# A change to a kernel

A Trainium2 kernel in raw Bass for eight cores. Each change is traced through the code before it is run; then its result is given, and at the end why.

## The inputs

From the reference program:

~~~python
kernel_name = 'mk_seq_preln_d1_jaxref_1024_f5beac'
def setup_inputs(seed: int = 0):
    np.random.seed(seed)
    _w = jnp.asarray
    def _L0_attn_setup():
        import jax, jax.numpy as jnp
        import numpy as np
        HEADS = 16
        key = jax.random.key(seed)
        k0, k1, k2, k3 = jax.random.split(key, 4)
        B, S, E, D = (4, 2048, 1024, 64)
        return {'x': jax.random.normal(k0, (B, S, E), dtype=jnp.float32), 'Wq': jax.random.normal(k1, (E, D), dtype=jnp.float32) * E ** (-0.5), 'Wk': jax.random.normal(k2, (E, D), dtype=jnp.float32) * E ** (-0.5), 'Wv': jax.random.normal(k3, (E, D), dtype=jnp.float32) * E ** (-0.5)}
    _L0_attn_in = _L0_attn_setup()
    def _L0_ffn_setup():
        import jax, jax.numpy as jnp
        import numpy as np
        DIM = 1024
        def _reference_tuple_inner(x, W_r, W_k, W_v, mu_r, mu_k):
            B, T, C = x.shape
            x_prev = jnp.concatenate([jnp.zeros((B, 1, C), x.dtype), x[:, :-1, :]], axis=1)
            xr = mu_r * x + (1.0 - mu_r) * x_prev
            xk = mu_k * x + (1.0 - mu_k) * x_prev
            r = jax.nn.sigmoid(jnp.einsum('btc,dc->btd', xr, W_r))
            k = jnp.einsum('btc,dc->btd', xk, W_k)
            k_act = jnp.square(jax.nn.relu(k))
            out = r * jnp.einsum('btc,dc->btd', k_act, W_v)
            new_state = x[:, -1, :]
            return (out, new_state)
        key = jax.random.key(seed)
        ks = jax.random.split(key, 6)
        B, T, C = (8, 2048, DIM)
        x = jax.random.normal(ks[0], (B, T, C), dtype=jnp.float32)
        s = 1.0 / np.sqrt(C)
        W_r = jax.random.uniform(ks[1], (C, C), jnp.float32, -s, s)
        W_k = jax.random.uniform(ks[2], (C, C), jnp.float32, -s, s)
        W_v = jax.random.uniform(ks[3], (C, C), jnp.float32, -s, s)
        mu_r = jax.random.uniform(ks[4], (C,), jnp.float32)
        mu_k = jax.random.uniform(ks[5], (C,), jnp.float32)
        return {'x': x, 'W_r': W_r, 'W_k': W_k, 'W_v': W_v, 'mu_r': mu_r, 'mu_k': mu_k}
    _L0_ffn_in = _L0_ffn_setup()
    _d = {
        "L0_attn_x": _L0_attn_in["x"],
        "L0_attn_Wq": _L0_attn_in["Wq"],
        "L0_attn_Wk": _L0_attn_in["Wk"],
        "L0_attn_Wv": _L0_attn_in["Wv"],
        "L0_ffn_W_r": _L0_ffn_in["W_r"],
        "L0_ffn_W_k": _L0_ffn_in["W_k"],
        "L0_ffn_W_v": _L0_ffn_in["W_v"],
        "L0_ffn_mu_r": _L0_ffn_in["mu_r"],
        "L0_ffn_mu_k": _L0_ffn_in["mu_k"],
    }
    _x0 = _d["L0_attn_x"]
    _d["L0_attn_x"] = jax.random.normal(jax.random.fold_in(jax.random.key(seed), 1), (4, 4096, 1024), dtype=_x0.dtype)
    del _x0
    return _d
~~~

## The kernel

This version passes the check below. Parts that the changes do not touch are left out, as marked.

~~~python
import numpy as np
from contextlib import ExitStack
import concourse.bass as bass
import concourse.mybir as mybir
from concourse.bass_utils import run_bass_kernel_spmd
F32 = mybir.dt.float32
BF16 = mybir.dt.bfloat16
AF = mybir.ActivationFunctionType
ALU = mybir.AluOpType
AX = mybir.AxisListType
S = 4096
C = 1024
D = 64
CT = 8
KT = 32
TT = 32
TOWN = 16
EPS = 1e-5
RC = 1.0 / C
# ... lines 20 to 27 stand in the diff
    for kt in range(4):
        for n in range(4):
            groups[n].append((kt, 512 * n, 512))
    for kt in range(4, 8):
        groups[1].append((kt, 0, 1024))
    for kt in range(8, 12):
        groups[2].append((kt, 0, 1024))
    for kt in range(4, 12):
        groups[3].append((kt, 1024, 1024))
    for kt in range(12, 16):
        for i0 in (0, 1024):
            groups[3].append((kt, i0, 1024))
    for kt in range(16, 20):
        for i0 in (0, 1024):
            groups[4].append((kt, i0, 1024))
    for kt in range(16):
        groups[5].append((kt, 2048, 1024))
    for kt in range(16):
        groups[7].append((kt, 3072, 1024))
    for kt in range(16, 20):
        for i0 in (2048, 3072):
            groups[7].append((kt, i0, 1024))
    for kt in range(20, 32):
# ... lines 51 to 53 left out
def build_program():
    nc = bass.Bass("TRN2", target_bir_lowering=False)
    x_in = nc.dram_tensor("x_in", [S, C], F32, kind="ExternalInput").ap()
    wqk_in = nc.dram_tensor("wqk_in", [128, 8 * 128], F32, kind="ExternalInput").ap()
    wv_in = nc.dram_tensor("wv_in", [128, 8 * D], F32, kind="ExternalInput").ap()
    wr_in = nc.dram_tensor("wr_in", [128, 8 * C], F32, kind="ExternalInput").ap()
    wk_in = nc.dram_tensor("wk_in", [128, 8 * C], F32, kind="ExternalInput").ap()
    wv2_in = nc.dram_tensor("wv2_in", [128, 8 * C], F32, kind="ExternalInput").ap()
# ... lines 62 to 64 left out
    idsw_in = nc.dram_tensor("idsw_in", [128, 256], F32, kind="ExternalInput").ap()
# ... lines 66 to 68 left out
    NU = len(units)
# ... lines 70 to 72 left out
    last_unit = {}
    halo_unit = {}
    ps_after = []
    cnt = 0
    for n, g in enumerate(groups):
        for u in g:
# ... lines 79 to 81 left out
            k_ = pieces.get(u[0], 0)
            ell_col.append(8 * u[0] + k_)
            pieces[u[0]] = k_ + 1
            last_unit[u[0]] = e_
            if u[1] == 3072:
                halo_unit[u[0]] = e_
            cnt += 2 if u[2] == 1024 else 1
# ... lines 89 to 99 stand in the diff
        onesf = e(nc.sbuf_tensor("onesf", [128, 128], F32))
        mhalf = e(nc.sbuf_tensor("mhalf", [128, 2], F32))
        dumb = e(nc.sbuf_tensor("dumb", [128, 4], F32))
        bnst = e(nc.sbuf_tensor("bnst", [128, 4, 12], F32))
        ag = e(nc.sbuf_tensor("ag", [128, TT, 2], F32))
        nmean = e(nc.sbuf_tensor("nmean", [128, TT], F32))
        vpe = e(nc.sbuf_tensor("vpe", [128, TT], F32))
# ... lines 107 to 117 stand in the diff
        negm = e(nc.sbuf_tensor("negm", [128, KT], F32))
        ellp = e(nc.sbuf_tensor("ellp", [128, KT * 8], F32))
        ell = e(nc.sbuf_tensor("ell", [128, KT], F32))
        rell = e(nc.sbuf_tensor("rell", [128, KT], F32))
        hx = e(nc.sbuf_tensor("hx", [128, 16], F32))
        hs = e(nc.sbuf_tensor("hs", [128, 8], F32))
        hz = e(nc.sbuf_tensor("hz", [128, 8], F32))
        junkL = e(nc.sbuf_tensor("junkL", [128, 3, 1024 + KT], BF16))
        vs = e(nc.sbuf_tensor("vs", [128, KT * D], BF16))
# ... lines 127 to 131 left out
        wqk_cm = [nc.sbuf_tensor("wqk", [128, 8, 128], BF16),
                  nc.sbuf_tensor("wv", [128, 8, D], BF16)]
        wqk, wv = opens(wqk_cm)
        closes(wqk_cm)
        xf_cm = [nc.sbuf_tensor("xf", [128, TOWN, D], F32)]
        xf, = [e(cm) for cm in xf_cm]
# ... lines 138 to 140 left out
        x1_cm = [nc.sbuf_tensor("x1", [128, TOWN, C], F32)]
        x1, = [e(cm) for cm in x1_cm]
# ... lines 143 to 147 left out
        r1b_cm = [nc.sbuf_tensor("wr", [128, 8, C], BF16),
                  nc.sbuf_tensor("wk", [128, 8, C], BF16),
                  nc.sbuf_tensor("wv2", [128, 8, C], BF16),
                  nc.sbuf_tensor("z1T", [128, 8, 1040], BF16)]
        wr, wk, wv2, z1T = [e(cm) for cm in r1b_cm]
# ... lines 153 to 155 left out
        r1c_cm = [nc.sbuf_tensor("xr", [128, 8, 512], BF16),
                  nc.sbuf_tensor("z1", [128, 2, C], BF16),
                  nc.sbuf_tensor("z1k", [128, C], BF16),
                  nc.sbuf_tensor("fill1", [128, 448], F32)]
        xr, z1, z1k, _f1 = [e(cm) for cm in r1c_cm]
        r2a_cm = [nc.sbuf_tensor("qk1", [128, S], BF16),
# ... lines 162 to 165 left out
                  nc.sbuf_tensor("v_sb", [128, 4, 2, 4, D], BF16)]
        qk1, qk2, Prot, junk, vT, v_sb = opens(r2a_cm)
        closes(r2a_cm)
        r2b_cm = [nc.sbuf_tensor("dxk", [128, 2, 8, 512], BF16),
                  nc.sbuf_tensor("rr", [128, 4, C], BF16),
                  nc.sbuf_tensor("ka", [128, 8, 512], BF16),
                  nc.sbuf_tensor("tmp", [128, C], F32),
# ... lines 173 to 180 stand in the diff
        closes(tx_cm)
        F.append(e(nc.psum_tensor("F2", [128, 1024], F32)))
        tb_cm = [nc.psum_tensor(f"tb{i}", [128, 8, 128], BF16) for i in range(2)]
        tb = opens(tb_cm)
        closes(tb_cm)
# ... lines 186 to 192 stand in the diff
        D_WV = sem("D_WV")
        D_C = sem("D_C")
        D_X = [sem(f"D_X{s}") for s in range(8)]
        D_ZT = [sem(f"D_ZT{s}") for s in range(8)]
        D_R = [sem(f"D_R{t}") for t in range(TOWN)]
        D_WR = sem("D_WR")
        D_WK = sem("D_WK")
        D_WV2 = sem("D_WV2")
        D_T2 = [sem(f"D_T2{i}") for i in range(2)]
# ... lines 202 to 217 left out
        P_MX = sem("P_MX")
        V_MX = sem("V_MX")
        P_S = sem("P_S")
# ... lines 221 to 238 stand in the diff
        V_XR = sem("V_XR")
        V_XK = sem("V_XK")
        P_R = sem("P_R")
# ... lines 242 to 248 left out
        P_H = sem("P_H")
        V_H = sem("V_H")
        G_H = sem("G_H")
        block = e(nc.Block())
        def own_p(kt):
            return P0[:, kt, :] if kt < 16 else Prot[:, kt % 4, :]
        zt_n = lambda i: 16 * ((i - NPT) // 8 + 1)
# ... lines 256 to 266 stand in the diff
            def load_x(i):
                if i >= 8:
                    sy.wait_ge(G_Z, i - 7)
                sy.dma_start(out=xst[:, i % 8, :],
                             in_=x_in[i * 128:(i + 1) * 128, :]).then_inc(D_X[i % 8], 16)
            def turn_z(i):
                sc = i // 8
                sy.wait_ge(G_Z, i + 1)
                if i % 8 == 0:
                    sy.wait_ge(P_QK, 2 * (sc - 2) + 2)
                    sy.wait_ge(P_V, 2 * (sc - 2) + 2)
                sy.dma_start_transpose(
# ... lines 279 to 285 left out
            load_x(25)
            for i in range(18, 24):
# ... lines 288 to 303 stand in the diff
                        s = x1_n(q + 1, j) - 1
                        t_ = LN2SEQ[s] if s < 16 else 3
                        c0 = 16 + 128 * (t_ % 8)
                        if s < 16:
# ... lines 308 to 314 stand in the diff
                            ).then_inc(D_T2[s % 2], 16)
                for j in range(4):
                    t_ = 4 * FBLK[q] + j
                    for h in range(2 if 4 * q + j == 15 else 1):
                        cs = slice(512 * h, 512 * h + 512) if 4 * q + j == 15 else slice(0, C)
                        sy.wait_ge(V_Y, 4 * q + j + 1 + h)
                        sy.dma_start(out=y_out[t_ * 128:(t_ + 1) * 128, cs],
                                     in_=x1[:, t_, cs]).then_inc(D_Y, 16)
            sy.wait_ge(D_Y, 16 * (TOWN + 1))
        @block.gpsimd
        def _(g):
            g.dma_start(out=idsw[:, :], in_=idsw_in).then_inc(D_ID, 16)
# ... lines 327 to 330 left out
            def scale(a, w, n):
                g.wait_ge(V_ST, 3 * (a + w))
                g.tensor_scalar(nmean[:, a:a + w], ag[:, a:a + w, 0], -1.0, None,
                                ALU.mult).then_inc(G_ST, 1)
                g.tensor_scalar(vpe[:, a:a + w], ag[:, a:a + w, 1], EPS, None,
                                ALU.add).then_inc(G_ST, 1)
                g.wait_ge(G_ST, 3 * n + 2)
                g.tensor_tensor(rstd[:, a:a + w], vpe[:, a:a + w],
                                bass.AP(mhalf, 0, [[2, 128], [0, w]]),
                                ALU.pow).then_inc(G_ST, 1)
                g.wait_ge(G_ST, 3 * n + 3)
            def apply(i):
                if NPT <= i - 8:
                    g.wait_ge(D_ZT[i % 8], zt_n(i - 8))
                elif i >= 8:
                    g.wait_ge(P_T, i - 7)
                g.tensor_scalar(zst[:, i % 8, :], xst[:, i % 8, :],
                                nmean[:, i:i + 1], rstd[:, i:i + 1],
                                ALU.add, ALU.mult).then_inc(G_Z, 1)
# ... lines 350 to 356 left out
            g.wait_ge(G_Z, TT)
            for i in range(TT - 8, TT):
# ... lines 359 to 368 stand in the diff
                g.tensor_tensor(fold[:, 0:512], x1[:, t_, 0:512], x1[:, t_, 512:1024],
                                ALU.add).then_inc(G_XF, 1)
                g.wait_ge(G_XF, n + 1)
                g.tensor_tensor(fold[:, 512:768], fold[:, 0:256], fold[:, 256:512],
                                ALU.add).then_inc(G_XF, 1)
                g.wait_ge(G_XF, n + 2)
                g.tensor_tensor(fold[:, 768:896], fold[:, 512:640], fold[:, 640:768],
                                ALU.add).then_inc(G_XF, 1)
# ... lines 377 to 391 stand in the diff
        @block.vector
        def _(v):
# ... lines 394 to 399 left out
            def stats_b(i):
                v.bn_stats(bnst[:, i % 4, 6:12], xst[:, i % 8, 512:1024]).then_inc(V_ST, 1)
                v.wait_ge(V_ST, 3 * i + 2)
                v.bn_aggr(ag[:, i, :], bnst[:, i % 4, :]).then_inc(V_ST, 1)
# ... lines 404 to 406 left out
            def t_evac(i):
                v.wait_ge(P_T, i + 1)
                v.tensor_copy(zT[:, i // 8, :, (i % 8) * 128:(i % 8 + 1) * 128],
                              tx[i % 2][:, :, :]).then_inc(V_T, 1)
            def qk_evac(n):
                v.wait_ge(P_QK, n + 1)
                v.tensor_copy(qk1[:, n * 512:(n + 1) * 512], tf[0][:, :]).then_inc(V_QK, 1)
            def sw_evac(n):
                v.wait_ge(P_SW, n + 1)
                v.tensor_copy(qk2[:, n * 512:(n + 1) * 512], tf[1][:, :]).then_inc(V_SW, 1)
            def v_evac(sc):
                v.wait_ge(P_V, 2 * sc + 2)
                v.tensor_copy(vT[:, sc % 2, :], tf[1][:, :]).then_inc(V_V, 1)
            def vt_evac(sc):
                v.wait_ge(P_VT, sc + 1)
                v.tensor_copy(v_sb[:, sc, :, :, :],
                              tb[1][:, 0:4, :].rearrange("p m (h d) -> p h m d", d=D)
                              ).then_inc(V_VT, 1)
            def mx(n):
                v.wait_ge(P_MX, n + 1)
                v.reduce_max(negm[:, 4 * n:4 * n + 4],
                             tf[0][:, :].rearrange("p (a b) -> p a b", b=128),
# ... lines 429 to 499 left out
            for kt in range(KT):
                v.wait_ge(A_EXP, last_unit[kt] + 1)
                v.reduce_sum(ell[:, kt:kt + 1], ellp[:, 8 * kt:8 * kt + pieces[kt]],
                             axis=AX.X).then_inc(V_VS, 1)
                v.wait_ge(V_VS, 3 * kt + 1)
                v.reciprocal(rell[:, kt:kt + 1], ell[:, kt:kt + 1]).then_inc(V_VS, 1)
# ... lines 506 to 513 stand in the diff
                v.wait_ge(G_XF, 4 * t_ + 4)
                v.tensor_tensor(
                    x1[:, t_, :], x1[:, t_, :],
                    bass.AP(out_tok, t_ * D, [[TOWN * D, 128], [0, 16], [1, D]]),
# ... lines 518 to 560 stand in the diff
            def mix_d(c0, w, o, q, n_d):
                v.tensor_tensor(dxk[:, q % 2, :, o:o + w], z1T[:, :, c0:c0 + w],
                                z1T[:, :, c0 - 1:c0 + w - 1], ALU.subtract).then_inc(V_D, 1)
                v.wait_ge(V_D, n_d)
            def mix_r(c0, w, o, q):
                for ct in range(CT):
# ... lines 567 to 573 stand in the diff
                for ct in range(CT):
# ... lines 575 to 599 stand in the diff
                    v.wait_ge(P_H, 3)
                    v.wait_ge(V_H, 3)
                    v.reduce_sum(hs[:, 0:2],
                                 tf[1][:, 0:16].rearrange("p (a b) -> p a b", b=8),
                                 axis=AX.X).then_inc(V_H, 1)
                    v.wait_ge(V_H, 4)
                    v.tensor_scalar(hs[:, 5:7], hs[:, 0:2], RC, None,
                                    ALU.mult).then_inc(V_H, 1)
                    v.wait_ge(V_H, 5)
                    v.tensor_tensor(hs[:, 2:3], hs[:, 5:6], hs[:, 5:6],
                                    ALU.mult).then_inc(V_H, 1)
                    v.wait_ge(V_H, 6)
# ... lines 612 to 617 stand in the diff
                    ln2_x1(6)
                    ln2_x1(7)
                    ln2_x1(8)
                    ln2_stats(2)
                    ln2_shift(2)
                if q == 1:
                    for s in range(9, 13):
                        ln2_x1(s)
                if q == 2:
                    for s in range(13, 16):
                        ln2_x1(s)
                    v.wait_ge(G_H, 1)
                    v.tensor_scalar(hz[:, :], hx[:, 0:8], hs[:, 5:6], hs[:, 4:5],
                                    ALU.subtract, ALU.mult).then_inc(V_H, 1)
                    v.wait_ge(V_H, 8)
                    v.tensor_scalar(z1T[:, :, 15], hz[:, :], hmask[:, 0:1], None,
                                    ALU.mult).then_inc(V_H, 1)
                    v.wait_ge(V_H, 9)
                if q < 3:
# ... lines 637 to 639 left out
                        v.wait_ge(P_K, 4 * q)
                    for h in range(2):
# ... lines 642 to 648 stand in the diff
                    t_ = 4 * FBLK[q] + j
                    v.wait_ge(P_F, 4 * q + j + 1)
# ... lines 651 to 653 left out
                    if 4 * q + j < 15:
                        v.tensor_tensor(tmp[:, :], F[(8 + j) % 3][:, :], rr[:, j, :],
                                        ALU.mult).then_inc(V_TMP, 1)
                        v.wait_ge(V_TMP, 4 * q + j + 1)
                        v.tensor_tensor(x1[:, t_, :], x1[:, t_, :], tmp[:, :],
                                        ALU.add).then_inc(V_Y, 1)
                    else:
                        for h in range(2):
                            cs = slice(512 * h, 512 * h + 512)
                            v.wait_ge(P_F, 16 + h)
                            v.tensor_tensor(tmp[:, cs], F[(8 + j) % 3][:, cs], rr[:, j, cs],
                                            ALU.mult).then_inc(V_TMP, 1)
# ... lines 666 to 680 stand in the diff
            swap = idsw[:, 128:256]
            def T(i):
# ... lines 683 to 685 left out
                elif i >= 2:
                    t.wait_ge(A_T, i - 1)
                for ct in range(CT):
                    ins = t.transpose(tx[i % 2][:, ct, :],
                                      zst[:, i % 8, ct * 128:(ct + 1) * 128], ident)
                ins.then_inc(P_T, 1)
            def QK(n):
# ... lines 693 to 696 left out
                elif n < 4:
# ... lines 698 to 703 left out
                for ct in range(CT):
                    ins = t.matmul(tf[0][:, :], wqk[:, ct, :],
                                   zT[:, (n // 2) % 2, ct, (n % 2) * 512:(n % 2 + 1) * 512],
                                   start=(ct == 0), stop=(ct == CT - 1),
                                   skip_group_check=True)
                ins.then_inc(P_QK, 1)
            def SW(n):
# ... lines 711 to 713 left out
                elif n:
                    t.wait_ge(V_VT, n // 2)
                t.matmul(tf[1][:, :], swap, qk1[:, n * 512:(n + 1) * 512],
                         start=True, stop=True, skip_group_check=True).then_inc(P_SW, 1)
            def MX(n):
# ... lines 719 to 723 left out
                for a in range(4):
                    kt = 4 * n + a
                    ins = t.matmul(tf[0][:, a * 128:(a + 1) * 128],
                                   kk[h, kt * 128:(kt + 1) * 128], qq[h, 0:512:4],
                                   start=True, stop=True, skip_group_check=True,
                                   tile_position=(64 if n else 0, 0))
                ins.then_inc(P_MX, 1)
            def VP(sc):
# ... lines 732 to 734 left out
                for ct in range(CT):
                    for h in range(2):
                        ins = t.matmul(tf[1][64 * h:64 * h + 64, :], wv[:, ct, :],
                                       zT[:, sc % 2, ct, h * 512:(h + 1) * 512],
                                       start=(ct == 0), stop=(ct == CT - 1),
                                       skip_group_check=True, tile_position=(0, 64 * h))
                        if ct == CT - 1:
                            ins.then_inc(P_V, 1)
            def VT(sc):
                t.wait_ge(V_V, sc + 1)
                for m in range(4):
                    ins = t.transpose(tb[1][:, m, :],
                                      vT[:, sc % 2, m * 128:(m + 1) * 128], ident)
                ins.then_inc(P_VT, 1)
            def fill(u_):
                kt, i0, w = units[u_]
                if u_ in g_first:
                    t.wait_ge(V_SW, g_first[u_] + 1)
                if u_ == NF2:
                    t.wait_ge(V_T, NPT - NA)
                if f_prev[u_] >= 0:
                    t.wait_ge(A_EXP, f_prev[u_] + 1)
                f = F[f_of[u_]]
                t.matmul(f[:, 0:512], qk2[0:64, kt * 128:(kt + 1) * 128],
                         qk1[0:64, i0:i0 + 512], start=True, stop=True,
                         skip_group_check=True, tile_position=(0, 0)).then_inc(P_S, 1)
                if w == 1024:
                    t.matmul(f[:, 512:1024], qk1[64:128, kt * 128:(kt + 1) * 128],
                             qk2[64:128, i0 + 512:i0 + 1024], start=True, stop=True,
# ... lines 764 to 776 stand in the diff
                for _ in range(n):
                    fill(begun)
                    begun += 1
# ... lines 780 to 849 left out
            MX(7)
            scores(1)
# ... lines 852 to 900 stand in the diff
                                       wr[:, ct, hh * 512:(hh + 1) * 512],
                                       start=(ct == 0), stop=(ct == CT - 1),
# ... lines 903 to 911 stand in the diff
                    t.wait_ge(A_RL, 4 * q + 1)
# ... lines 913 to 918 stand in the diff
                                       start=(ct == 0), stop=(ct == CT - 1),
                                       skip_group_check=True)
                ins.then_inc(P_K, 1)
            def V(q, j):
                if j == 0:
                    t.wait_ge(A_RL, 4 * q + 3)
                    t.wait_ge(A_KA, 4 * q + 4)
                    if q == 0:
                        t.wait_ge(D_WV2, 16)
# ... lines 928 to 934 left out
                for i in range(16):
                    dt, hh = (i % 8, i // 8) if last else (i // 2, i % 2)
                    ins = t.matmul(F[(8 + j) % 3][:, hh * 512:(hh + 1) * 512],
                                   ka[:, dt, j * 128:(j + 1) * 128],
                                   wv2[:, dt, hh * 512:(hh + 1) * 512],
                                   start=(dt == 0), stop=(dt == CT - 1),
# ... lines 941 to 948 stand in the diff
            for q in range(4):
                if q >= 1:
                    R(q, 0)
                    R(q, 1)
                    R(q, 2)
                for k_ in range(4):
# ... lines 955 to 972 stand in the diff
                if q == 0:
                    t.wait_ge(V_C, 2)
                    t.wait_ge(V_H, 3)
                    t.matmul(tf[1][:, 0:16], onesf[:, :], hx[:, :], start=True, stop=True,
                             skip_group_check=True).then_inc(P_H, 1)
        @block.scalar
        def _(sc):
            sc.wait_ge(V_C, 3)
            sc.activation(dumb[:, 1:2], dumb[:, 0:1], AF.Exp)
            def t_evac(i):
                sc.wait_ge(P_T, i + 1)
                sc.activation(zT[:, i // 8, :, (i % 8) * 128:(i % 8 + 1) * 128],
                              tx[i % 2][:, :, :], AF.Copy).then_inc(A_T, 1)
            def exps(u_):
                kt, i0, w = units[u_]
# ... lines 988 to 994 stand in the diff
                    dst = junk[:, u_ % 3, :]
                else:
                    dst = junkL[:, u_ % 3, 31 - kt:31 - kt + 1024]
                sc.wait_ge(P_S, ps_after[u_])
                sc.activation(dst, F[f_of[u_]][:, 0:w], AF.Exp, bias=negm[:, kt:kt + 1],
                              accum_out=ellp[:, ell_col[u_]:ell_col[u_] + 1]
                              ).then_inc(A_EXP, 1)
            for i in range(NA):
# ... lines 1003 to 1039 stand in the diff
                    sc.wait_ge(V_TMP, 4 * (q - 1) + j + 1)
                f = F[j % 3] if j < 3 else F[1]
                sc.activation(rr[:, j, :], f[:, :], AF.Sigmoid).then_inc(A_SIG, 1)
            def relu_sq(q, k_):
                sc.wait_ge(P_K, 4 * q + k_ + 1)
                sc.activation(rl[:, k_ % 2, :], F[k_ % 3][:, :], AF.Relu).then_inc(A_RL, 1)
                if q >= 1 and k_ == 0:
                    sc.wait_ge(P_F, 4 * q)
# ... lines 1048 to 1065 stand in the diff
            for q in range(4):
                if q >= 1:
                    sig(q, 0)
# ... lines 1069 to 1071 left out
                if nx:
                    ln2_apply(nx[0])
                relu_sq(q, 0)
                if nx:
                    ln2_apply(nx[1])
                relu_sq(q, 1)
                if nx:
                    ln2_apply(nx[2])
                relu_sq(q, 2)
                if nx and nx[3] < 16:
                    ln2_apply(nx[3])
# ... lines 1083 to 1085 left out
def kernel(L0_attn_x, L0_attn_Wq, L0_attn_Wk, L0_attn_Wv,
# ... lines 1087 to 1101 left out
    wr, wk, wv2 = rows(Wr.T), rows(Wkf.T), rows(Wvf.T)
    mu_sb = np.ascontiguousarray(
        np.concatenate([mur.reshape(8, 128).T, muk.reshape(8, 128).T], axis=1))
    ident = np.eye(128, dtype=np.float32)
# ... lines 1106 to 1130 left out
~~~

## The check

Each version is built for the chip and then run in the instruction-level simulator with its race detector on. The run must end, and the outputs must be finite and agree with the reference within bounds. A version can fail by a data race, a semaphore race, a deadlock, NaN or inf, wrong values, a read of memory that it has not written, or a refusal by the build. The simulator fills memory that was never written with NaN and refuses most reads of bytes that still belong to an earlier tile.

## Change 1, to the kernel above

~~~diff
--- before.py
+++ after.py
@@ -20,8 +20,10 @@
 NPT = 16
 NA = 8
 NF2 = 20
+NB = 64
 FBLK = [1, 2, 3, 0]
 LN2SEQ = [3] + list(range(4, 16)) + [0, 1, 2]
+LN2OUT = [4, 3, 5, 6, 7] + list(range(8, 16)) + [0, 1, 2]
 _PROGRAM_CACHE = {}
 def unit_order():
     groups = [[], [], [], [], [], [], [], []]
@@ -89,11 +91,22 @@
             ps_after.append(cnt)
     f_of = [u % 2 if u < NF2 else (u - NF2 + 2) % 3 for u in range(NU)]
     f_prev = [max([p for p in range(u) if f_of[p] == f_of[u]], default=-1) for u in range(NU)]
+    out_after = {}
+    out_pos = {}
+    for u in range(NB, NU):
+        ready = [k for k in range(KT) if k not in out_pos and last_unit[k] + 4 <= u]
+        if ready and (u - NB) % 2 == 0:
+            kt = min([k for k in ready if k >= 16], default=ready[0])
+            out_after[u] = kt
+            out_pos[kt] = len(out_pos)
+    for kt in range(KT):
+        if kt not in out_pos:
+            out_pos[kt] = len(out_pos)
+    out_seq = sorted(out_pos, key=out_pos.get)
     ctx = ExitStack()
     e = ctx.enter_context
     with ctx:
         idsw = e(nc.sbuf_tensor("idsw", [128, 256], BF16))
-        identf = e(nc.sbuf_tensor("identf", [128, 128], F32))
         mu = e(nc.sbuf_tensor("mu", [128, 16], F32))
         hmask = e(nc.sbuf_tensor("hmask", [128, 1], F32))
         xh = e(nc.sbuf_tensor("xh", [128, 8], F32))
@@ -107,11 +120,7 @@
         rstd = e(nc.sbuf_tensor("rstd", [128, TT], F32))
         so = e(nc.sbuf_tensor("so", [128, TOWN], F32))
         sp = e(nc.sbuf_tensor("sp", [128, TOWN], F32))
-        mo = e(nc.sbuf_tensor("mo", [128, TOWN], F32))
-        mean2 = e(nc.sbuf_tensor("mean2", [128, TOWN], F32))
         nmean2 = e(nc.sbuf_tensor("nmean2", [128, TOWN], F32))
-        sm2 = e(nc.sbuf_tensor("sm2", [128, TOWN], F32))
-        var2 = e(nc.sbuf_tensor("var2", [128, TOWN], F32))
         vpe2 = e(nc.sbuf_tensor("vpe2", [128, TOWN], F32))
         rstd2 = e(nc.sbuf_tensor("rstd2", [128, TOWN], F32))
         nmr2 = e(nc.sbuf_tensor("nmr2", [128, TOWN], F32))
@@ -173,8 +182,8 @@
                   nc.sbuf_tensor("out_tok", [128, TOWN, D], F32),
                   nc.sbuf_tensor("rl", [128, 2, 1024], BF16)]
         dxk, rr, ka, tmp, out_tok, rl = [e(cm) for cm in r2b_cm]
-        outT = tmp
         w8 = tmp[:, 0:512].rearrange("p (a d) -> p a d", d=D)
+        od8 = tmp[:, 512:1024].rearrange("p (a d) -> p a d", d=D)
         F = [e(nc.psum_tensor(f"F{i}", [128, 1024], F32)) for i in range(2)]
         tx_cm = [nc.psum_tensor(f"tx{i}", [128, 8, 128], BF16) for i in range(2)]
         tx = opens(tx_cm)
@@ -186,7 +195,7 @@
         tf_cm = [nc.psum_tensor(f"tf{i}", [128, 512], F32) for i in range(2)]
         tf = opens(tf_cm)
         closes(tf_cm)
-        acc = e(nc.psum_tensor("acc", [128, 1024], F32))
+        acc = e(nc.psum_tensor("acc", [128, TOWN, D], F32))
         sem = lambda name: e(nc.semaphore(name))
         D_ID = sem("D_ID")
         D_WQK = sem("D_WQK")
@@ -221,18 +230,17 @@
         A_EXP = sem("A_EXP")
         V_VS = sem("V_VS")
         P_O = sem("P_O")
-        A_OT = sem("A_OT")
-        V_OT = sem("V_OT")
-        P_OTT = sem("P_OTT")
         A_TOK = sem("A_TOK")
         G_XF = sem("G_XF")
         V_X1 = sem("V_X1")
+        G_X1 = sem("G_X1")
         V_ST2 = sem("V_ST2")
         R_ST2 = sem("R_ST2")
         V_NM = sem("V_NM")
         A_SD = sem("A_SD")
         A_Z1 = sem("A_Z1")
         P_T2 = sem("P_T2")
+        V_T2 = sem("V_T2")
         A_T2 = sem("A_T2")
         G_C0 = sem("G_C0")
         V_D = sem("V_D")
@@ -256,11 +264,14 @@
         def vkt(kt):
             return v_sb[:, kt // 8, (kt // 4) % 2, kt % 4, :]
         c_blk = lambda q: 16 + 512 * (FBLK[q] % 2)
-        xr_n = lambda q, j: min(j + 1, 3) if q == 0 else 2 * q + 2 + j // 2
+        xr_n = lambda q, j: 8 + j if q == 0 else 2 * q + 10 + j // 2
+        xk_n = lambda q: 8 + q
         LN2GRP = [(3, 8), (8, 16), (0, 3)]
         ln2_grp = lambda t_: 0 if 3 <= t_ < 8 else 1 if t_ >= 8 else 2
         x1_n = lambda q, j: 2 + 4 * q + j
-        NP2 = 5
+        NP2 = 3
+        GX1 = {1: 1, 3: 2, 4: 3}
+        vx1_n = lambda s: s + 1 - sum(p < s for p in GX1)
         t2_n = lambda s: 16 * ((s - NP2) // 2 + 1)
         @block.sync
         def _(sy):
@@ -288,16 +299,20 @@
                 turn_z(i)
             for i in range(26, TT):
                 load_x(i)
-            sy.dma_start(out=identf[:, :], in_=idsw_in[:, 0:128]).then_inc(D_C, 16)
             sy.dma_start(out=mu[:, :], in_=mu_in).then_inc(D_C, 16)
             sy.dma_start(out=hmask[:, :], in_=hmask_in).then_inc(D_C, 16)
             sy.dma_start(out=xh[:, :], in_=xh_in).then_inc(D_C, 16)
             for i in range(24, TT):
                 turn_z(i)
             for t_ in range(TOWN):
-                sy.wait_ge(P_O, 4 * (t_ + 1))
+                sy.wait_ge(P_O, out_pos[t_] + 1)
                 sy.dma_start(out=x1[:, t_, :],
                              in_=x_in[t_ * 128:(t_ + 1) * 128, :]).then_inc(D_R[t_], 16)
+            for s in range(NP2, 5):
+                c0 = 16 + 128 * (LN2SEQ[s] % 8)
+                sy.wait_ge(A_Z1, s + 1)
+                sy.dma_start_transpose(out=z1T[:, :, c0:c0 + 128],
+                                       in_=z1[:, s % 2, :]).then_inc(D_T2[s % 2], 16)
             for q in range(4):
                 if q < 3:
                     for j in range(4):
@@ -308,7 +323,8 @@
                             sy.wait_ge(A_Z1, s + 1)
                         else:
                             sy.wait_ge(D_T2[s % 2], t2_n(s - 2))
-                        sy.wait_ge(V_XK, q)
+                        if q >= 1:
+                            sy.wait_ge(V_XK, xk_n(q - 1))
                         sy.dma_start_transpose(
                             out=z1T[:, :, c0:c0 + 128],
                             in_=z1[:, s % 2, :] if s < 16 else z1k[:, :]
@@ -359,10 +375,6 @@
                 g.wait_ge(D_ZT[i % 8], zt_n(i))
             g.dma_start(out=wr[:, :, :].rearrange("p a b -> p (a b)"),
                         in_=wr_in).then_inc(D_WR, 16)
-            g.dma_start(out=wk[:, :, :].rearrange("p a b -> p (a b)"),
-                        in_=wk_in).then_inc(D_WK, 16)
-            g.dma_start(out=wv2[:, :, :].rearrange("p a b -> p (a b)"),
-                        in_=wv2_in).then_inc(D_WV2, 16)
             for t_ in range(TOWN):
                 g.wait_ge(D_R[t_], 16)
                 n = 4 * t_
@@ -377,15 +389,29 @@
                 g.wait_ge(G_XF, n + 3)
                 g.tensor_tensor(xf[:, t_, :], fold[:, 768:832], fold[:, 832:896],
                                 ALU.add).then_inc(G_XF, 1)
+                if t_ == 4:
+                    g.dma_start(out=wk[:, :, :].rearrange("p a b -> p (a b)"),
+                                in_=wk_in).then_inc(D_WK, 16)
+                if t_ == 8:
+                    g.dma_start(out=wv2[:, :, :].rearrange("p a b -> p (a b)"),
+                                in_=wv2_in).then_inc(D_WV2, 16)
+            g.wait_ge(A_TOK, 1)
+            for s in GX1:
+                t_ = LN2SEQ[s]
+                g.wait_ge(G_XF, 4 * t_ + 4)
+                g.tensor_tensor(
+                    x1[:, t_, :], x1[:, t_, :],
+                    bass.AP(out_tok, t_ * D, [[TOWN * D, 128], [0, 16], [1, D]]),
+                    ALU.add).then_inc(G_X1, 1)
             for i in (1, 2):
                 a, b = LN2GRP[i]
-                g.wait_ge(V_ST2, 11 * i + 11)
+                g.wait_ge(V_ST2, 7 * i + 6)
                 g.wait_ge(R_ST2, i)
                 g.tensor_tensor(rstd2[:, a:b], vpe2[:, a:b],
                                 bass.AP(mhalf, 0, [[2, 128], [0, b - a]]),
                                 ALU.pow).then_inc(R_ST2, 1)
-            g.wait_ge(A_T2, 5)
-            g.wait_ge(V_XK, 1)
+            g.wait_ge(D_T2[0], t2_n(4))
+            g.wait_ge(V_XK, xk_n(0))
             g.tensor_copy(z1T[:, :, 15:16], z1T[:, :, 1039:1040]).then_inc(G_C0, 1)
             g.wait_ge(V_H, 7)
             g.tensor_tensor(hs[:, 4:5], hs[:, 3:4], mhalf[:, 0:1], ALU.pow).then_inc(G_H, 1)
@@ -506,8 +532,6 @@
                 v.wait_ge(V_VS, 3 * kt + 2)
                 v.tensor_scalar(vs[:, kt * D:(kt + 1) * D], vkt(kt),
                                 rell[:, kt:kt + 1], None, ALU.mult).then_inc(V_VS, 1)
-            v.wait_ge(P_O, 4 * KT)
-            v.tensor_copy(outT[:, 512:1024], acc[:, 512:1024]).then_inc(V_OT, 1)
             def ln2_x1(s):
                 t_ = LN2SEQ[s]
                 v.wait_ge(D_R[t_], 16)
@@ -518,43 +542,33 @@
                     ALU.add).then_inc(V_X1, 1)
             def ln2_stats(i):
                 a, b = LN2GRP[i]
-                n = 11 * i
-                o = out_tok[:, a:b, :]
+                n = 7 * i
+                o = acc[:, a:b, :] if i == 0 else out_tok[:, a:b, :]
                 w = w8[:, 0:b - a, :]
+                od = od8[:, 0:b - a, :]
                 v.reduce_sum(so[:, a:b], o, axis=AX.X).then_inc(V_ST2, 1)
                 if i:
                     v.wait_ge(V_ST2, n)
-                v.scalar_tensor_tensor(w, o, 8.0, xf[:, a:b, :],
+                v.scalar_tensor_tensor(w, xf[:, a:b, :], 0.125, o,
                                        ALU.mult, ALU.add).then_inc(V_ST2, 1)
                 v.wait_ge(V_ST2, n + 1)
-                v.tensor_scalar(mo[:, a:b], so[:, a:b], 1.0 / D, None,
-                                ALU.mult).then_inc(V_ST2, 1)
-                v.wait_ge(V_ST2, n + 2)
-                v.tensor_tensor(w, w, o, ALU.mult).then_inc(V_ST2, 1)
+                v.scalar_tensor_tensor(od, bass.AP(so, a, [[TOWN, 128], [1, b - a], [0, D]]),
+                                       -1.0 / D, o, ALU.mult, ALU.add).then_inc(V_ST2, 1)
                 v.wait_ge(V_ST2, n + 3)
-                v.tensor_tensor(mean2[:, a:b], mo[:, a:b], ag[:, a:b, 0],
-                                ALU.add).then_inc(V_ST2, 1)
+                v.tensor_tensor(w, w, od, ALU.mult).then_inc(V_ST2, 1)
                 v.wait_ge(V_ST2, n + 4)
                 v.reduce_sum(sp[:, a:b], w, axis=AX.X).then_inc(V_ST2, 1)
                 v.wait_ge(V_ST2, n + 5)
-                v.tensor_tensor(sm2[:, a:b], mean2[:, a:b], ag[:, a:b, 0],
-                                ALU.add).then_inc(V_ST2, 1)
-                v.wait_ge(V_ST2, n + 6)
-                v.scalar_tensor_tensor(var2[:, a:b], sp[:, a:b], 2.0 * RC, ag[:, a:b, 1],
+                v.scalar_tensor_tensor(vpe2[:, a:b], sp[:, a:b], 1.0 / D, vpe[:, a:b],
                                        ALU.mult, ALU.add).then_inc(V_ST2, 1)
-                v.wait_ge(V_ST2, n + 7)
-                v.tensor_tensor(sm2[:, a:b], sm2[:, a:b], mo[:, a:b],
-                                ALU.mult).then_inc(V_ST2, 1)
-                v.tensor_scalar(nmean2[:, a:b], mean2[:, a:b], -1.0, None,
-                                ALU.mult).then_inc(V_ST2, 1)
-                v.wait_ge(V_ST2, n + 9)
-                v.scalar_tensor_tensor(vpe2[:, a:b], var2[:, a:b], EPS, sm2[:, a:b],
-                                       ALU.add, ALU.subtract).then_inc(V_ST2, 1)
+                v.scalar_tensor_tensor(nmean2[:, a:b], so[:, a:b], -1.0 / D, ag[:, a:b, 0],
+                                       ALU.mult, ALU.subtract).then_inc(V_ST2, 1)
             def ln2_shift(i):
                 a, b = LN2GRP[i]
                 if i == 0:
                     v.wait_ge(A_SD, 1)
                     v.reciprocal(rstd2[:, a:b], vpe2[:, a:b]).then_inc(R_ST2, 1)
+                v.wait_ge(V_ST2, 7 * i + 7)
                 v.wait_ge(R_ST2, i + 1)
                 v.tensor_tensor(nmr2[:, a:b], nmean2[:, a:b], rstd2[:, a:b],
                                 ALU.mult).then_inc(V_NM, 1)
@@ -567,7 +581,8 @@
                     ins = v.scalar_tensor_tensor(
                         xr[:, ct, o:o + w], dxk[:, q % 2, ct, o:o + w], mu[:, ct:ct + 1],
                         z1T[:, ct, c0 - 1:c0 + w - 1], ALU.mult, ALU.add)
-                ins.then_inc(V_XR, 1)
+                    if ct == CT - 1 or q == 0 and o == 0:
+                        ins.then_inc(V_XR, 1)
             def mix_k(q):
                 c0 = c_blk(q)
                 v.wait_ge(V_XR, xr_n(q, 3))
@@ -575,25 +590,35 @@
                     ins = v.scalar_tensor_tensor(
                         dxk[:, q % 2, ct, :], dxk[:, q % 2, ct, :], mu[:, 8 + ct:9 + ct],
                         z1T[:, ct, c0 - 1:c0 + 511], ALU.mult, ALU.add)
-                ins.then_inc(V_XK, 1)
+                    if ct == CT - 1 or q == 0:
+                        ins.then_inc(V_XK, 1)
+            v.wait_ge(P_O, KT)
+            v.wait_ge(G_XF, 4 * 8)
+            ln2_stats(0)
+            ln2_shift(0)
+            v.wait_ge(P_H, 2)
+            v.tensor_copy(hs[:, 7:8], F[0][:, 0:1]).then_inc(V_H, 1)
             v.wait_ge(A_TOK, 1)
             ln2_x1(0)
-            v.wait_ge(A_TOK, 2)
-            v.wait_ge(G_XF, 4 * TOWN)
-            ln2_stats(0)
-            ln2_shift(0)
-            for s in range(1, 5):
-                ln2_x1(s)
-            v.wait_ge(D_C, 64)
-            v.wait_ge(A_T2, 2)
+            ln2_x1(2)
+            v.wait_ge(P_T2, 1)
+            v.tensor_copy(z1T[:, :, c_blk(0):c_blk(0) + 128], tx[1][:, :, :]).then_inc(V_T2, 1)
+            v.wait_ge(P_T2, 2)
+            v.tensor_copy(z1T[:, :, c_blk(0) - 1:c_blk(0)],
+                          tx[0][:, :, 127:128]).then_inc(V_T2, 1)
+            v.wait_ge(D_C, 48)
+            v.wait_ge(V_T2, 2)
             mix_d(c_blk(0), 128, 0, 0, 1)
             mix_r(c_blk(0), 128, 0, 0)
-            v.wait_ge(A_T2, 3)
+            v.wait_ge(A_T2, 1)
             mix_d(c_blk(0) + 128, 128, 128, 0, 2)
             mix_r(c_blk(0) + 128, 128, 128, 0)
-            v.wait_ge(A_T2, 5)
-            mix_d(c_blk(0) + 256, 256, 256, 0, 3)
-            mix_r(c_blk(0) + 256, 256, 256, 0)
+            v.wait_ge(D_T2[1], t2_n(3))
+            mix_d(c_blk(0) + 256, 128, 256, 0, 3)
+            mix_r(c_blk(0) + 256, 128, 256, 0)
+            v.wait_ge(D_T2[0], t2_n(4))
+            mix_d(c_blk(0) + 384, 128, 384, 0, 4)
+            mix_r(c_blk(0) + 384, 128, 384, 0)
             for q in range(4):
                 mix_k(q)
                 if q == 1:
@@ -612,6 +637,14 @@
                     v.scalar_tensor_tensor(hs[:, 3:4], hs[:, 6:7], EPS, hs[:, 2:3],
                                            ALU.add, ALU.subtract).then_inc(V_H, 1)
                 if q == 0:
+                    v.wait_ge(V_H, 1)
+                    v.tensor_scalar(hx[:, 0:8], xh[:, :], hs[:, 7:8], None,
+                                    ALU.add).then_inc(V_H, 1)
+                    v.wait_ge(V_H, 2)
+                    v.tensor_tensor(hx[:, 8:16], hx[:, 0:8], hx[:, 0:8],
+                                    ALU.mult).then_inc(V_H, 1)
+                    v.wait_ge(A_TOK, 3)
+                    v.wait_ge(G_XF, 4 * TOWN)
                     ln2_stats(1)
                     ln2_x1(5)
                     ln2_shift(1)
@@ -642,7 +675,7 @@
                         c0 = c_blk(q + 1) + 256 * h
                         for s in (x1_n(q + 1, 2 * h) - 1, x1_n(q + 1, 2 * h + 1) - 1):
                             v.wait_ge(D_T2[s % 2], t2_n(s))
-                        mix_d(c0, 256, 256 * h, q + 1, 4 + 2 * q + h)
+                        mix_d(c0, 256, 256 * h, q + 1, 5 + 2 * q + h)
                         v.wait_ge(P_R, 4 * q + 2 * h + 2)
                         mix_r(c0, 256, 256 * h, q + 1)
                 for j in range(4):
@@ -666,15 +699,6 @@
                             v.wait_ge(V_TMP, 16 + h)
                             v.tensor_tensor(x1[:, t_, cs], x1[:, t_, cs], tmp[:, cs],
                                             ALU.add).then_inc(V_Y, 1)
-                    if q == 0 and j == 0:
-                        v.wait_ge(P_H, 2)
-                        v.tensor_copy(hs[:, 7:8], tf[0][:, 0:1]).then_inc(V_H, 1)
-                        v.wait_ge(V_H, 1)
-                        v.tensor_scalar(hx[:, 0:8], xh[:, :], hs[:, 7:8], None,
-                                        ALU.add).then_inc(V_H, 1)
-                        v.wait_ge(V_H, 2)
-                        v.tensor_tensor(hx[:, 8:16], hx[:, 0:8], hx[:, 0:8],
-                                        ALU.mult).then_inc(V_H, 1)
         @block.tensor
         def _(t):
             ident = idsw[:, 0:128]
@@ -764,13 +788,13 @@
                              skip_group_check=True, tile_position=(64, 0)).then_inc(P_S, 1)
             def out_mm(kt):
                 t.wait_ge(V_VS, 3 * kt + 3)
-                for w in (0, 2, 1, 3):
-                    half = w // 2
-                    t.matmul(acc[64 * half:64 * half + 64, (w % 2) * 512:(w % 2 + 1) * 512],
-                             vs[:, kt * D:(kt + 1) * D],
-                             own_p(kt)[:, w * 512:(w + 1) * 512],
-                             start=(kt == 0), stop=(kt == KT - 1), skip_group_check=True,
-                             tile_position=(0, 64 * half)).then_inc(P_O, 1)
+                for i, t_ in enumerate(LN2OUT):
+                    ins = t.matmul(acc[:, t_, :], own_p(kt)[:, t_ * 128:(t_ + 1) * 128],
+                                   vs[:, kt * D:(kt + 1) * D],
+                                   start=(kt == out_seq[0]), stop=(kt == KT - 1),
+                                   skip_group_check=True)
+                    if i == 15 or kt == KT - 1 and i == 4:
+                        ins.then_inc(P_O, 1)
             begun = 0
             def scores(n):
                 nonlocal begun
@@ -852,49 +876,47 @@
             VP(3)
             scores(2)
             VT(3)
-            nxt = begun
-            done = 0
+            assert begun == NB
             t.wait_ge(V_MX, 8)
             t.wait_ge(V_VT, 4)
-            while nxt < NU:
-                fill(nxt)
-                if done < KT and last_unit[done] + 4 <= nxt:
-                    out_mm(done)
-                    done += 1
-                nxt += 1
-            for kt in range(done, KT):
+            for u_ in range(NB, NU):
+                fill(u_)
+                if u_ in out_after:
+                    out_mm(out_after[u_])
+            for kt in out_seq[len(out_after):]:
                 out_mm(kt)
             t.wait_ge(A_EXP, NU)
-            t.wait_ge(D_C, 64)
-            for j in range(8):
-                if j == 0:
-                    t.wait_ge(A_OT, 1)
-                if j == 4:
-                    t.wait_ge(V_OT, 1)
-                ins = t.transpose(F[0][:, j * 128:(j + 1) * 128],
-                                  outT[:, j * 128:(j + 1) * 128], identf[:, :])
-                if j % 4 == 3:
-                    ins.then_inc(P_OTT, 1)
-            def T2(s):
-                if s >= 2:
-                    t.wait_ge(A_T2, s - 1)
-                t.wait_ge(A_Z1, s + 1)
+            for kt in range(KT):
+                for h in range(2):
+                    ins = t.matmul(F[0][64 * h:64 * h + 64, 0:1],
+                                   vs[:, kt * D:(kt + 1) * D],
+                                   junkL[:, halo_unit[kt] % 3, 1054 - kt:1055 - kt],
+                                   start=(kt == 0), stop=(kt == KT - 1),
+                                   skip_group_check=True,
+                                   tile_position=(0, 64 * h))
+                    if kt == KT - 1:
+                        ins.then_inc(P_H, 1)
+            def T2(s, n, to):
+                t.wait_ge(A_Z1, n)
                 for ct in range(CT):
                     src = (z1k[:, ct * 128:(ct + 1) * 128] if s == 0
                            else z1[:, s % 2, ct * 128:(ct + 1) * 128])
-                    ins = t.transpose(tb[s % 2][:, ct, :], src, ident)
+                    ins = t.transpose(to[:, ct, :], src, ident)
                 ins.then_inc(P_T2, 1)
             def R(q, j):
-                t.wait_ge(V_XR, xr_n(q, j))
                 if q == 0 and j == 0:
                     t.wait_ge(D_WR, 16)
-                    t.wait_ge(A_TOK, 2)
+                    t.wait_ge(V_H, 1)
+                else:
+                    t.wait_ge(V_XR, xr_n(q, j))
                 if j < 3 and q >= 1:
                     t.wait_ge(V_TMP, 4 * (q - 1) + j + 2)
                 if j == 3:
                     t.wait_ge(A_RL, 4 * q + 2)
                 f = F[j % 3] if j < 3 else F[1]
                 for ct in range(CT):
+                    if q == 0 and j == 0:
+                        t.wait_ge(V_XR, ct + 1)
                     for hh in range(2):
                         ins = t.matmul(f[:, hh * 512:(hh + 1) * 512],
                                        xr[:, ct, j * 128:(j + 1) * 128],
@@ -903,9 +925,10 @@
                                        skip_group_check=True)
                 ins.then_inc(P_R, 1)
             def K(q, k_):
-                t.wait_ge(V_XK, q + 1)
                 if q == 0 and k_ == 0:
                     t.wait_ge(D_WK, 16)
+                else:
+                    t.wait_ge(V_XK, xk_n(q) if q else 8)
                 if k_ < 3:
                     t.wait_ge(A_SIG, 4 * q + k_ + 1)
                 else:
@@ -913,6 +936,8 @@
                 for dd in range(2):
                     dt = 2 * k_ + dd
                     for ct in range(CT):
+                        if q == 0 and k_ == 0 and dd == 0:
+                            t.wait_ge(V_XK, ct + 1)
                         ins = t.matmul(F[k_ % 3][:, dd * 512:(dd + 1) * 512],
                                        wk[:, ct, dt * 128:(dt + 1) * 128],
                                        dxk[:, q % 2, ct, :],
@@ -941,8 +966,10 @@
                                    skip_group_check=True)
                     if i == 15 or last and i == 7:
                         ins.then_inc(P_F, 1)
-            for s in range(NP2):
-                T2(s)
+            T2(1, 1, tx[1])
+            T2(0, 2, tx[0])
+            t.wait_ge(A_TOK, 3)
+            T2(2, 3, tb[0])
             R(0, 0)
             R(0, 1)
             R(0, 2)
@@ -955,18 +982,6 @@
                     K(q, k_)
                 R(q, 3)
                 V(q, 0)
-                if q == 0:
-                    t.wait_ge(A_T2, NP2)
-                    for kt in range(KT):
-                        for h in range(2):
-                            ins = t.matmul(tf[0][64 * h:64 * h + 64, 0:1],
-                                           vs[:, kt * D:(kt + 1) * D],
-                                           junkL[:, halo_unit[kt] % 3, 1054 - kt:1055 - kt],
-                                           start=(kt == 0), stop=(kt == KT - 1),
-                                           skip_group_check=True,
-                                           tile_position=(0, 64 * h))
-                            if kt == KT - 1:
-                                ins.then_inc(P_H, 1)
                 V(q, 1)
                 V(q, 2)
                 V(q, 3)
@@ -988,7 +1003,7 @@
                 if u_ in g_first:
                     sc.wait_ge(V_MX, g_first[u_] + 1)
                 if i0 == 0 and kt >= 20:
-                    sc.wait_ge(P_O, 4 * (kt - 3))
+                    sc.wait_ge(P_O, out_pos[kt - 4] + 1)
                 if i0 < 2048:
                     dst = own_p(kt)[:, i0:i0 + w]
                 elif i0 == 2048:
@@ -1003,37 +1018,29 @@
                 t_evac(i)
             for u_ in range(NU):
                 exps(u_)
-            sc.wait_ge(P_O, 4 * KT)
-            sc.activation(outT[:, 0:512], acc[:, 0:512], AF.Copy).then_inc(A_OT, 1)
             sc.activation(dumb[:, 2:3], dumb[:, 0:1], AF.Sqrt)
-            for h in range(2):
-                sc.wait_ge(P_OTT, h + 1)
-                sc.activation(
-                    out_tok[:, :, :].rearrange("p (h j) d -> p h j d",
-                                               h=2)[:, :, 4 * h:4 * h + 4, :],
-                    F[0][:, 512 * h:512 * h + 512].rearrange("p (j h d) -> p h j d", h=2, d=D),
-                    AF.Copy).then_inc(A_TOK, 1)
+            sc.wait_ge(P_O, KT)
+            sc.activation(out_tok[:, 3:8, :], acc[:, 3:8, :], AF.Copy).then_inc(A_TOK, 1)
+            sc.wait_ge(P_O, KT + 1)
+            sc.activation(out_tok[:, 8:16, :], acc[:, 8:16, :], AF.Copy).then_inc(A_TOK, 1)
+            sc.activation(out_tok[:, 0:3, :], acc[:, 0:3, :], AF.Copy).then_inc(A_TOK, 1)
             def ln2_apply(s):
                 t_ = LN2SEQ[s]
-                sc.wait_ge(V_X1, s + 1)
+                if s in GX1:
+                    sc.wait_ge(G_X1, GX1[s])
+                else:
+                    sc.wait_ge(V_X1, vx1_n(s))
                 sc.wait_ge(V_NM, ln2_grp(t_) + 1)
-                if 3 <= s < NP2 + 2:
-                    sc.wait_ge(P_T2, s - 1)
-                elif s >= NP2 + 2:
+                if s == 3:
+                    sc.wait_ge(P_T2, 1)
+                elif s == 4:
+                    sc.wait_ge(P_T2, 3)
+                elif s > 4:
                     sc.wait_ge(D_T2[s % 2], t2_n(s - 2))
                 sc.activation(z1k[:, :] if s == 0 else z1[:, s % 2, :], x1[:, t_, :],
                               AF.Identity,
                               bias=nmr2[:, t_:t_ + 1],
                               scale=rstd2[:, t_:t_ + 1]).then_inc(A_Z1, 1)
-            def t2_evac(s):
-                c0 = 16 + 128 * (LN2SEQ[s] % 8)
-                sc.wait_ge(P_T2, s + 1)
-                if s == 0:
-                    sc.activation(z1T[:, :, 527:528], tb[0][:, :, 127:128],
-                                  AF.Copy).then_inc(A_T2, 1)
-                else:
-                    sc.activation(z1T[:, :, c0:c0 + 128], tb[s % 2][:, :, :],
-                                  AF.Copy).then_inc(A_T2, 1)
             def sig(q, j):
                 sc.wait_ge(P_R, 4 * q + j + 1)
                 if q >= 1:
@@ -1048,18 +1055,16 @@
                 sc.wait_ge(A_RL, 4 * q + k_ + 1)
                 sc.activation(ka[:, 2 * k_:2 * k_ + 2, :].rearrange("p a b -> p (a b)"),
                               rl[:, k_ % 2, :], AF.Square).then_inc(A_KA, 1)
-            sc.wait_ge(V_ST2, 11)
+            sc.wait_ge(V_ST2, 6)
             sc.activation(vpe2[:, 3:8], vpe2[:, 3:8], AF.Sqrt).then_inc(A_SD, 1)
+            ln2_apply(1)
             ln2_apply(0)
-            ln2_apply(1)
-            t2_evac(0)
             ln2_apply(2)
-            t2_evac(1)
             ln2_apply(3)
-            t2_evac(2)
+            sc.wait_ge(P_T2, 3)
+            sc.activation(z1T[:, :, c_blk(0) + 128:c_blk(0) + 256], tb[0][:, :, :],
+                          AF.Copy).then_inc(A_T2, 1)
             ln2_apply(4)
-            t2_evac(3)
-            t2_evac(4)
             sig(0, 0)
             sig(0, 1)
             sig(0, 2)
~~~

### Trace

1. Hunks in order.
- `NB`, `LN2OUT` added; `out_after`, `out_pos`, `out_seq` computed.
- `identf`, `mo`, `mean2`, `sm2`, `var2` removed; `outT` becomes `od8`, a view of `tmp`.
- `acc` becomes `[128, TOWN, D]` F32.
- `A_OT`, `V_OT`, `P_OTT` removed; `G_X1`, `V_T2` added; `xr_n`, `xk_n`, `NP2`, `GX1`, `vx1_n` set.
- Sync: residual loads wait on `out_pos`; transposes for s = 3, 4 added.
- GpSimd: `wk`, `wv2` loads moved; three x1 adds added; `V_ST2` waits renumbered.
- Vector: `acc` copy removed; `ln2_stats` shortened to 7 operations, reading `acc` for group 0; halo work and `z1T` evacuations moved.
- Tensor: `out_mm` rewritten, halo matmul moved to `F[0]`, `T2` into `tx` and `tb`, finer waits in `R` and `K`.
- Scalar: `P_O` waits change; `out_tok` is copied straight from `acc`; applies reordered.

2. Is the unit order consistent with 64? The printed appends give 16 + 4 + 4 + 16 + 8 + 16 = 64 units in groups 0 to 5. Group 7 then begins with `(kt, 3072)` for kt 0 to 15 at u = 64 to 79. `last_unit[0]` is 64, so `out_mm(0)` follows fill 68 and `out_seq[0]` is 0. The loop body for kt 20 to 31 is left out; if it appends four units per kt, kt 20 begins at u = 88.

3. Can `sc.wait_ge(P_O, out_pos[kt - 4] + 1)` deadlock? For kt 20 it needs `out_mm(16)`. `last_unit[16]` is 81, so it is ready at 85 and placed at u = 86, since kt >= 16 is preferred. For kt 21, kt 17 is ready at 87 and placed at 88, before fill 92. kt 31 finishes last, so the tail ends on it and `stop` and the extra increment fall there. This closes.

4. What do the bits of PSUM do in the new `out_mm`? `acc[:, t_, :]` is 64 fp32 columns, 256 bytes, so bank 0 of `acc` holds t_ 0 to 7 and bank 1 holds 8 to 15. Every slice of kt 0 carries `start=(kt == out_seq[0])`. The Trainium skill's PSUM page states that a first matmul clears the written-bits of its whole 2 KiB bank over its quadrants, without changing data. In bank 0 the order is 4, 3, 5, 6, 7, 0, 1, 2. After slice 2 only its 64 columns keep the bit; in bank 1 only slice 15 does. On the second `out_mm` the other 14 slices find the bit clear and overwrite. The share of key tile 0 is lost from 14 of 16 token tiles, with finite results. The old code had one start per bank and half of the partitions, over 512 columns, so it lost nothing. Is the loss beyond the bounds? One key tile in 32 vanishes from the attention sum, which is added to x. The size relative to x depends on the scores, so this is a fault whose visibility is not settled here.

5. Which engines touch `acc` at the end? For kt 31, index 4 is t_ 7, and `if i == 15 or kt == KT - 1 and i == 4` raises `P_O` to 32 there. Earlier kts gave 31 increments, so 32 means slices 4, 3, 5, 6, 7 are complete. Tensor then writes 8 to 15 in bank 1 and 0, 1, 2 in bank 0, with `P_O` reaching 33 after slice 2.

6. Is Scalar held until those bank 0 writes end? Its lines are `sc.wait_ge(P_O, KT)` and a copy of `acc[:, 3:8, :]`, bank 0. The wait passes at 32. Tensor writes `acc[:, 0:3, :]`, the same bank and all four quadrants, with no wait between index 4 and index 15. The addresses differ, columns 0 to 191 against 192 to 511, but the PSUM page gives a collision by bank and quadrant, not by address. Nothing orders this read against the writes.

7. Does Vector join? `v.wait_ge(P_O, KT)` and `v.wait_ge(G_XF, 4 * 8)` precede `ln2_stats(0)`, whose `o = acc[:, a:b, :]` is also slices 3 to 7. Its `reduce_sum` and the following scalar_tensor_tensor operations read bank 0. `G_XF` at 32 says nothing about slices 0 to 2: those come from matmuls of kt 31, and GpSimd's folds read x1. Vector also runs beside Scalar's copy with no wait between the two; the page counts reads by two engines in one bank as a collision. The removed code had Scalar on columns 0 to 511 and Vector on 512 to 1023, separate banks, and both after the final increment.

8. Could timing keep them apart? After index 4, eight small matmuls in bank 1 precede the three in bank 0, while Scalar copies 320 elements per partition. Those lengths are of similar order, and no semaphore separates them. Scalar and Vector released by the same increment overlap more plainly, provided GpSimd's folds are already done.

9. Is `tb[0]` safe for `T2(2)`? `tb` and `tf` are closed before `acc` is opened, so they share its banks. `t.wait_ge(A_TOK, 3)` follows all Scalar reads of `acc`, and `A_Z1` at 3 follows `V_NM`, which follows Vector's reads. This closes.

10. Are `F[0]` and `tx` safe? The halo matmul follows `A_EXP` at NU, and `R(0, 0)` waits `V_H` at 1, after the copy. `tx` lies on `F2`; `R(0, 2)` waits `V_XR` at 10, which follows `V_T2` at 2. This closes.

11. Do the z1 slots hold? Apply 3 reuses slot 1 after `P_T2` 1, and apply 4 reuses slot 0 after `P_T2` 3. Sync waits `A_Z1` at 4 and 5. `vx1_n(5)` is 3, matching Vector's order 0, 2, 5. The seven statistics operations match 7 * i + 6 for `vpe2`. The `wk` and `wv2` moves keep their own semaphores.

12. Weighing. Two faults stand. The repeated `start` is certain on every schedule but appears only in the final comparison, and its size is not settled. The bank 0 access by Tensor, Scalar and Vector around `P_O` = 32 lacks any ordering and would be met while the run is going. The forecast is a report of a PSUM bank conflict first, with wrong values as the close alternative.

Verdict before the run: it fails with a data race (chance of passing: 10 in 100).

### Result

The version failed with a data race.

~~~text
PsumBankConflict: PSUM bank conflict (core 0): Activation READ(acc) and the earlier PE WRITE(acc) both use PSUM bank 6, partitions 0-31, and nothing orders them: the earlier instruction is PE instruction #1080 and engine Activation is only synchronized with PE instructions through #1069.
Prior Instruction I-2722 :  PE Matmult out=[dt.float32@acc_set+128:[[1024, 128], [1, 64]]] in=[dt.bfloat16@vs_set+1984:[[2048, 128], [1, 64]], dt.bfloat16@Prot_set+6400:[[8192, 128], [1, 128]]] start_tensor_calc=False stop_tensor_calc=True tile_size=(128, 128) tile_position=(0, 0)  update:S[P_O]++1
Current Instruction I-3999 : ACT Activation out=[dt.float32@out_tok_set+192:[[1024, 128], [1, 320]]] in=[dt.float32@acc_set+192:[[1024, 128], [1, 320]], 0, 1, 0] func=ActivationFunctionType.Copy  update:S[A_TOK]++1
~~~

## Trying a fix

Step 6 found it: PE #1080 writes `acc` from element 128, slice 2; Activation, released after #1069 (slice 7), reads from 192, both in bank 6. Slices 0 to 2 must precede the count KT. Steps 4 and 7 name the repeated starts and Scalar-Vector overlap, also mended.

~~~diff
--- before.py
+++ after.py
@@ -24,5 +24,5 @@
 FBLK = [1, 2, 3, 0]
 LN2SEQ = [3] + list(range(4, 16)) + [0, 1, 2]
-LN2OUT = [4, 3, 5, 6, 7] + list(range(8, 16)) + [0, 1, 2]
+LN2OUT = [4, 3, 5, 6, 7, 0, 1, 2] + list(range(8, 16))
 _PROGRAM_CACHE = {}
 def unit_order():
@@ -792,7 +792,8 @@
                     ins = t.matmul(acc[:, t_, :], own_p(kt)[:, t_ * 128:(t_ + 1) * 128],
                                    vs[:, kt * D:(kt + 1) * D],
-                                   start=(kt == out_seq[0]), stop=(kt == KT - 1),
+                                   start=(kt == out_seq[0] and i in (0, 8)),
+                                   stop=(kt == KT - 1),
                                    skip_group_check=True)
-                    if i == 15 or kt == KT - 1 and i == 4:
+                    if i == 15 or kt == KT - 1 and i == 7:
                         ins.then_inc(P_O, 1)
             begun = 0
@@ -1021,4 +1022,5 @@
             sc.activation(dumb[:, 2:3], dumb[:, 0:1], AF.Sqrt)
             sc.wait_ge(P_O, KT)
+            sc.wait_ge(V_ST2, 3)
             sc.activation(out_tok[:, 3:8, :], acc[:, 3:8, :], AF.Copy).then_inc(A_TOK, 1)
             sc.wait_ge(P_O, KT + 1)
~~~

Index 7 now ends the first bank, so count KT covers slices 0 to 7. Scalar waits for Vector's third statistic, the last that reads `acc`; Vector reaches it without `A_TOK`, so no cycle arises. One start per bank lets the other slices overwrite on their first pass and accumulate later. The main risk is a further fault that the early stop hid, in left-out lines or in the later transposes. Chance of passing: 77 in 100.

The patched version passed the check.

The pass confirms the order around `P_O`; the starts and `sc.wait_ge(V_ST2, 3)` were not tested alone, nor was the patched version run on a chip. It cures the fault and keeps Vector's reads of `acc`. It gives up the copy's overlap with those reads and the release after five slices; Scalar now also waits for GpSimd's folds. "must precede" is too strong: a wait of both readers, Scalar and Vector, for `KT + 1` would order the writes first too.

## Why change 1 failed

The deciding rule is the one on the Trainium skill's PSUM page: two engines conflict by bank and quadrant, not by address, and reads count. Before the change both evacuations waited for the last increment of `P_O`, and they took separate banks. On a chip, accesses that overlap raise `PSUM_COLLISION` and can return wrong data.

The trace in hindsight. The forecast was right, and by the true cause. Step 6 decided it, with step 5's count of 32 at index 4 and 33 at index 15. Steps 2 and 3 rest partly on the left-out append for kt 20 to 31, as step 2 says; step 8 guesses at timing, and the message needs only the missing order.

The second fault, step 4's `start=(kt == out_seq[0])` on every slice, stands in the failing version; its effect there was not seen, because the race came first. In the patched version `i in (0, 8)` leaves one start per bank. The message does not name step 7's reads by Scalar and Vector of one bank; the patched version orders them with `V_ST2`.

To carry over. When a matmul group signals partway so that readers may start early, check that no later matmul writes the same PSUM bank and quadrant without waiting for those readers, and that two engines released by one count do not access one bank and quadrant together. When accumulators are split into several slices per bank, also count the `start` flags in each bank and quadrant.
